# A change to a kernel

A Trainium2 kernel in raw Bass. Each change is traced through the code before it is run; then its result is given, and at the end why.

## The kernel

This version passes the check below. Parts that the changes do not touch are left out, as marked.

~~~python
from contextlib import ExitStack
import numpy as np
import concourse.bass as bass
from concourse import mybir
from concourse.bass import ds
ALU = mybir.AluOpType
ACT = mybir.ActivationFunctionType
F32 = mybir.dt.float32
BF16 = mybir.dt.bfloat16
I32 = mybir.dt.int32
AX = mybir.AxisListType
P = 128
EPS = 1e-5
def wait(eng, sem, value):
    if not (isinstance(value, int) and value <= 0):
        eng.wait_ge(sem, value)
class Steps:
    def __init__(self, eng, sem, unit, per_unit):
        self.eng, self.sem, self.base, self.per_unit, self.n = eng, sem, unit * per_unit, per_unit, 0
    def own(self, instruction):
        instruction.then_inc(self.sem, 1)
        self.n += 1
        self.eng.wait_ge(self.sem, self.base + self.n)
    def end(self):
        assert self.n == self.per_unit, (self.n, self.per_unit)
LN_STEPS = 7
def ln_variance(dve, s, X, stats, mv, ve, T, var_ready, carrier):
    for t in range(T):
        last = dve.bn_stats(stats[:, t, :], X[:, t, :])
    s.own(last)
    dve.memset(carrier, 0.0)
    for t in range(T):
        last = dve.bn_aggr(mv[:, t, :], stats[:, t, :])
    s.own(last)
    dve.tensor_scalar(ve[:, :], mv[:, :, 1], EPS, None, ALU.add).then_inc(var_ready, 1)
def ln_normalise(dve, s, X, HS, mv, ve, sd, rs, T, sd_ready, hs_ready, unit):
    dve.wait_ge(sd_ready, unit + 1)
    s.own(dve.reciprocal(rs[:, :], sd[:, :]))
    s.own(dve.tensor_tensor(sd[:, :], rs[:, :], rs[:, :], ALU.mult))
    s.own(dve.tensor_tensor(sd[:, :], sd[:, :], ve[:, :], ALU.mult))
    s.own(dve.tensor_scalar(sd[:, :], sd[:, :], -0.5, 1.5, ALU.mult, ALU.add))
    s.own(dve.tensor_tensor(rs[:, :], rs[:, :], sd[:, :], ALU.mult))
    for t in range(T):
        last = dve.tensor_scalar(HS[:, t, :], X[:, t, :], mv[:, t, 0:1], rs[:, t:t + 1],
                                 ALU.subtract, ALU.mult)
    last.then_inc(hs_ready, 1)
def region_rows(tokens):
    return tokens + P
def attend_and_route(nc, new_sem, tag, nth, x_in, xr_out, xs, bank, ident, tri, w, scratch, routing, dims,
                     fold):
    B, S, D, H, HD, KPH, E, F = dims
    T, DC, FC = S // P, D // P, F // P
    QUARTERS = 4
# ... lines 54 to 60 stand in the diff
    PER_Q = SC // QUARTERS
    GROUPS = SC // HQ
    SCORE_SCALE = 1.0 / float(np.sqrt(KPH))
    OUT_SCALE = 0.5 * 0.3
    START, END = nth * B, (nth + 1) * B
    A_FRONT, A_SCM, A_POST = LN_STEPS + 3, 3 * QUARTERS, T + 22
    PER_UNIT = SC + QUARTERS
    ROWS = 2 * T * 16
    HALF = 2 * len(TERMS) * 16
    q_scr, k_scr, m_scr = scratch
    ROW, CW, start_row = routing["ROW"], routing["CW"], routing["start_row"]
    def max_slot(q):
        return (q + 1) * PER_Q + min(HQ, SC - (q + 1) * PER_Q) + q
    def score_slot(i):
        return i + sum(1 for q in range(QUARTERS) if i >= (q + 1) * PER_Q + HQ)
    with ExitStack() as ctx:
        def sb(name, shape, dt=F32):
            return ctx.enter_context(nc.sbuf_tensor(f"{tag}_{name}", shape, dt))
        def sem(name):
            return new_sem(f"ffn_{name}")
        X, HS, XR = sb("x", [P, T, D]), sb("hs", [P, T, D]), sb("xr", [P, T, D])
        stats = sb("stats", [P, T, 6])
        mv = sb("mv", [P, T, 2])
        ve, sd, rs = sb("ve", [P, T]), sb("sd", [P, T]), sb("rs", [P, T])
        carrier = sb("carrier", [P, 1])
        hsT = sb("hsT", [P, DC, S])
        qf, kf = sb("qf", [P, S]), sb("kf", [P, S])
# ... lines 88 to 94 stand in the diff
        m3 = sb("m3", [P, T, PARTS, HQ], BF16)
        mT = sb("mT", [PARTS * HQ, S], BF16)
        PT = sb("PT", [P, 8, S])
        PVS = sb("PVS", [P, QUARTERS, S])
        rec = sb("rec", [P, T, H])
        AO = [sb(f"AO{i}", [P, T, H * KPH]) for i in range(2)]
        aoT = sb("aoT", [P, S])
        L = sb("L", [P, T, E])
        pr = sb("pr", [P, T, E])
        small = sb("small", [P, T])
        gt, eq = (qres[:, i * T * E * E:(i + 1) * T * E * E].rearrange("p (t e j) -> p t e j", t=T, e=E) for i in range(2))
        rank = sb("rank", [P, T, E])
        comb = sb("comb", [P, T, E])
        chosen = sb("chosen", [P, T, E], BF16)
        hot, picked = sb("hot", [P, T, 2, E]), sb("picked", [P, T, 2, E])
        row, rows_f, weights = sb("row", [P, T, E]), sb("rows_f", [P, T, 2]), sb("weights", [P, T, 2])
        rows_i = sb("rows_i", [P, T, 2], I32)
        pad_f, pad_i = sb("pad_f", [P, E]), sb("pad_i", [P, E], I32)
        zero_rows = sb("zero_rows", [P, H * KPH])
        zero, half = sb("zero", [P, 1]), sb("half", [P, T])
        pool_carrier = sb("pool_carrier", [P, 1])
        x_loaded, xr_ready, xr_stored = sem("x_loaded"), sem("xr_ready"), sem("xr_stored")
        var_ready, sd_ready, hs_ready = sem("var_ready"), sem("sd_ready"), sem("hs_ready")
        hsT_filled, hsT_ready = sem("hsT_filled"), sem("hsT_ready")
        q_filled, k_filled, v_filled = sem("q_filled"), sem("k_filled"), sem("v_filled")
        q_ready, k_ready, v_ready = sem("q_ready"), sem("k_ready"), sem("v_ready")
        q3_ready, k3_ready = sem("q3_ready"), sem("k3_ready")
        split_stored, half_loaded = sem("split_stored"), [sem(f"half_loaded{i}") for i in range(2)]
        scm_filled, scm_drained = sem("scm_filled"), sem("scm_drained")
        m3_ready, mT_filled = sem("m3_ready"), sem("mT_filled")
        m_stored, m_loaded = sem("m_stored"), [sem(f"m_loaded{q}") for q in range(QUARTERS)]
        sce_filled, probs_ready = sem("sce_filled"), sem("probs_ready")
        pv_used, pvs_ready = sem("pv_used"), sem("pvs_ready")
        pvT_filled, ao_ready = sem("pvT_filled"), sem("ao_ready")
        aoT_filled, aoT_ready = sem("aoT_filled"), sem("aoT_ready")
        router_filled, logits_ready, ex_ready = sem("router_filled"), sem("logits_ready"), sem("ex_ready")
        chosen_ready, prefix_filled, rows_ready, rows_stored = (
            sem("chosen_ready"), sem("prefix_filled"), sem("rows_ready"), sem("rows_stored"))
        pads_ready, pads_stored = sem("pads_ready"), sem("pads_stored")
        dve_front, dve_scm, dve_post, pool_front = sem("dve_front"), sem("dve_scm"), sem("dve_post"), sem("pool_front")
        xr_half = sem("xr_half")
        dve_pads, carried, rows_out = sem("dve_pads"), sem("carried"), sem("rows_out")
        owT_filled, owT_ready = sem("owT_filled"), sem("owT_ready")
        fold_filled, fold_ready = sem("fold_filled"), sem("fold_ready")
# ... lines 139 to 145 stand in the diff
            turn(None, None, START, None)
            if after_first is not None and fold is not None:
                after_first()
            turn(None, START, START + 1, None)
            if after_second is not None and fold is not None:
                after_second()
            turn(START, START + 1, START + 2, None)
            if after_third is not None and fold is not None:
                after_third()
            full = B - 3
            with eng.Fori(0, full // 2) as k:
                for odd in range(2):
                    b = k * 2 + (START + 1 + odd)
                    turn(b, b + 1, b + 2, b - 1, (START + 1 + odd) % 2)
            for b in range(START + 1 + full // 2 * 2, END + 1):
                turn(b if b < END else None, b + 1 if b + 1 < END else None,
                     b + 2 if b + 2 < END else None, b - 1)
        def parity(unit, offset, par):
            if par is not None:
                return (par + offset) % 2
            return unit % 2 if unit is not None else None
        block = ctx.enter_context(nc.Block())
        @block.sync
        def _(sp):
            def load(a):
                sp.dma_start(X[:, :, :], x_in[a - START].rearrange("(t p) d -> p t d", p=P)).then_inc(x_loaded, 16)
            def stack_half(a, half, par, free):
                if free is not None:
                    wait(sp, sce_filled, free)
                if half == 0:
                    sp.wait_ge(split_stored, a * 32 + 32)
                heads = slice(half * H // 2, (half + 1) * H // 2)
                for n, (i, j) in enumerate(TERMS):
                    at = slice(n * KPH, (n + 1) * KPH)
                    for to, source in ((QS[par], q_scr[i]), (KS[par], k_scr[j])):
                        sp.dma_start(to[at, heads, :], source.rearrange("(h k) t -> k h t", k=KPH)[:, heads, :]) \
                          .then_inc(half_loaded[half], 16)
            def maxima(a, q, par):
                sp.wait_ge(scm_drained, a * PER_UNIT + max_slot(q) + 1)
                sp.dma_start(m_scr[q], mT[:, :]).then_inc(m_stored, 16)
                sp.wait_ge(m_stored, (a * QUARTERS + q) * 16 + 16)
                sp.dma_start(QS[par][K_MAX:K_EXP, q * HQ:(q + 1) * HQ, :],
                             m_scr[q].rearrange("(c h) t -> c h t", h=HQ)).then_inc(m_loaded[q], 16)
            def turn(e, s, f, p, par=None):
                par_s, par_f = parity(s, 1, par), parity(f, 0, par)
                if f is not None:
                    sp.wait_ge(xr_ready, f + 1)
                    sp.dma_start(xr_out[f - START].rearrange("(t p) d -> p t d", p=P), XR[:, :, :]).then_inc(xr_stored, 16)
                    wait(sp, half_loaded[1], f * HALF)
                    if not isinstance(f, int) or f + 1 < END:
                        load(f + 1)
                    sp.wait_ge(q3_ready, f + 1)
                    sp.dma_start(q_scr.rearrange("c r t -> r c t"), q3[:, :, :]).then_inc(split_stored, 16)
                    sp.wait_ge(k3_ready, f + 1)
                    sp.dma_start(k_scr.rearrange("c r t -> r c t"), k3[:, :, :]).then_inc(split_stored, 16)
                if s is not None:
# ... lines 202 to 208 stand in the diff
                        maxima(s, q, par_s)
                if f is not None:
                    stack_half(f, 1, par_f, (e + 1) * SC if e is not None else None)
            load(START)
            if fold is not None:
                fold["load"](sp)
            run_turns(sp, turn)
            sp.wait_ge(xr_stored, 16 * END)
            sp.wait_ge(m_stored, 16 * QUARTERS * END)
            sp.wait_ge(split_stored, 32 * END)
            sp.wait_ge(rows_stored, ROWS * END)
            sp.wait_ge(pads_stored, 16 * E * (nth + 1))
        @block.gpsimd
        def _(pool):
# ... lines 223 to 238 stand in the diff
            nothing = zero[:, :].to_broadcast([P, S])
            def residual(a):
                pool.wait_ge(hs_ready, a + 1)
                wait(pool, xr_stored, a * 16)
                pool.tensor_tensor(XR[:, :, :], HS[:, :, :], half[:, :].unsqueeze(2).to_broadcast([P, T, D]),
                                   ALU.mult).then_inc(xr_half, 1)
                pool.wait_ge(xr_half, a + 1)
                pool.tensor_tensor(XR[:, :, :], XR[:, :, :], X[:, :, :], ALU.add).then_inc(xr_ready, 1)
            def split_k(a):
                s = Steps(pool, pool_front, a, 3)
                pool.wait_ge(k_ready, a + 1)
                wait(pool, split_stored, a * 32)
                s.own(pool.tensor_tensor(k3[:, 0, :], kf[:, :], nothing, ALU.add))
                s.own(pool.tensor_tensor(kres[:, :], kf[:, :], k3[:, 0, :], ALU.subtract))
                s.own(pool.tensor_tensor(k3[:, 1, :], kres[:, :], nothing, ALU.add))
                pool.tensor_tensor(k3[:, 2, :], kres[:, :], k3[:, 1, :], ALU.subtract).then_inc(k3_ready, 1)
                s.end()
            def send_rows(a, par):
                pool.wait_ge(ao_ready, (a + 1) * T)
                pool.wait_ge(rows_ready, a + 1)
                pool.wait_ge(rows_out, a + 1)
                pool.tensor_tensor(pool_carrier[:, :], zero[:, :], zero[:, :], ALU.add).then_inc(carried, 1)
                for t in range(T):
                    for n in range(2):
                        pool.indirect_dma_start(
                            out=xs, out_offset=bass.IndirectOffsetOnAxis(ap=rows_i[:, t, n:n + 1], axis=0),
                            in_=AO[par][:, t, :], in_offset=None).then_inc(rows_stored, 16)
                pool.wait_ge(carried, a + 2)
                pool.wait_ge(rows_stored, (a + 1) * ROWS)
                pool.tensor_tensor(pool_carrier[:, :], zero[:, :], zero[:, :], ALU.add).then_inc(rows_out, 1)
            def turn(e, s, f, p, par=None):
                if f is not None:
                    residual(f)
                    split_k(f)
# ... lines 273 to 279 stand in the diff
                pool.tensor_tensor(w["logit_b"][:, :], fold["small"][:, E:2 * E], w["router_b"][:, :],
                                   ALU.add).then_inc(folded, 1)
                pool.tensor_tensor(w["b1"][:, :], w["b1"][:, :], fold["small"][:, 2 * E:], ALU.add).then_inc(folded, 1)
            run_turns(pool, turn, after_second=complete_biases)
            pool.wait_ge(pads_ready, nth + 1)
            for e in range(E):
                pool.indirect_dma_start(
                    out=xs, out_offset=bass.IndirectOffsetOnAxis(ap=pad_i[:, e:e + 1], axis=0),
                    in_=zero_rows[:, :], in_offset=None).then_inc(pads_stored, 16)
        @block.scalar
        def _(act):
            def root(a):
                act.wait_ge(var_ready, a + 1)
                act.activation(sd[:, :], ve[:, :], ACT.Sqrt).then_inc(sd_ready, 1)
            def evacuate_hsT(a):
                for c in range(DC):
                    act.wait_ge(hsT_filled, a * DC + c + 1)
                    act.activation(hsT[:, c, :], SIDE[c], ACT.Copy).then_inc(hsT_ready, 1)
            def evacuate_qk(a):
                wait(act, q3_ready, a)
                act.wait_ge(q_filled, a + 1)
                act.activation(qf[:, :], SIDE[0][:, :], ACT.Identity, bias=w["q_bs"][:, 0:1],
                               scale=SCORE_SCALE).then_inc(q_ready, 1)
                wait(act, k3_ready, a)
                act.wait_ge(k_filled, a + 1)
                act.activation(kf[:, :], SIDE[1][:, :], ACT.Identity, bias=w["k_b"][:, 0:1]).then_inc(k_ready, 1)
            def evacuate_aoT(a):
                act.wait_ge(aoT_filled, a + 1)
                act.activation(aoT[:, :], SIDE[0][:, :], ACT.Copy).then_inc(aoT_ready, 1)
            def router_exp(a):
                act.wait_ge(logits_ready, a + 1)
                act.activation(L[:, :, :], L[:, :, :], ACT.Exp).then_inc(ex_ready, 1)
            def pv_out(a, q):
                if q == 0:
                    wait(act, pvT_filled, a * T)
                act.wait_ge(pv_used, a * SC + (q + 1) * PER_Q)
                act.activation(PVS[:, q, :], PVB[:, :], ACT.Copy).then_inc(pvs_ready, 1)
            FRONT = {0: root, 4: evacuate_hsT, 5: evacuate_qk}
            POST = {3: evacuate_aoT, 7: router_exp}
            def turn(e, s, f, p, par=None):
                for g in range(GROUPS):
                    if e is not None:
                        for i in range(g * HQ, (g + 1) * HQ):
                            act.wait_ge(sce_filled, e * SC + i + 1)
                            wait(act, pv_used, e * SC + i - 7)
                            act.activation(PT[:, i % 8, :], SCE[i % 2][:, :], ACT.Exp).then_inc(probs_ready, 1)
                    if f is not None and g in FRONT:
                        FRONT[g](f)
                    if p is not None and g in POST:
                        POST[g](p)
                    if e is not None and g % HQ == 0 and g >= HQ:
                        pv_out(e, g // HQ - 1)
                if e is not None:
                    pv_out(e, QUARTERS - 1)
            def evacuate_folds():
                act.wait_ge(owT_filled, 1)
                act.activation(fold["owT"][:, :, :].rearrange("p c k -> p (c k)"), SCE[0][:, 0:D], ACT.Copy).then_inc(owT_ready, 1)
                for e in range(E):
                    act.wait_ge(fold_filled, e + 1)
                    act.activation(w["w1"][:, e * F:(e + 1) * F], SCE[(e + 1) % 2][:, 0:F], ACT.Copy).then_inc(fold_ready, 1)
                act.wait_ge(small_filled, 1)
                act.activation(fold["small"][:, :], PVB[:, 0:E * (2 + FC)], ACT.Copy).then_inc(small_ready, 1)
            run_turns(act, turn, after_first=evacuate_folds)
        @block.vector
        def _(dve):
            def evacuate_v(a, par, n):
                if n == 0:
                    wait(dve, pv_used, (a - 1) * SC)
                    dve.wait_ge(v_filled, a + 1)
                for t in (2 * n, 2 * n + 1):
                    last = dve.tensor_tensor(V[par][:, t, :, 0:KPH],
                                             SIDE[1][:, t * P:(t + 1) * P].rearrange("p (h k) -> p h k", k=KPH),
                                             w["v_b"][:, :].rearrange("p (h k) -> p h k", k=KPH), ALU.add)
                if n == 1:
                    last.then_inc(v_ready, 1)
            def variance(a, s, n):
                if n == 0:
                    dve.wait_ge(x_loaded, a * 16 + 16)
                    ln_variance(dve, s, X, stats, mv, ve, T, var_ready, carrier[:, :])
            def normalise(a, s, n):
# ... lines 360 to 385 left out
            def evacuate_mT(a, q):
                dve.wait_ge(mT_filled, a * QUARTERS + q + 1)
                wait(dve, m_stored, (a * QUARTERS + q) * 16)
                dve.tensor_copy(mT[:, :], SCM[max_slot(q) % 3].bitcast(BF16)[0:PARTS * HQ, 0:S]).then_inc(scm_drained, 1)
            def divide(ts):
                def piece(a, s, n, par):
                    for t in ts[n - 2:n - 1] if n >= 2 else ():
                        dve.wait_ge(pvT_filled, a * T + t + 1)
                        out = SIDE[t % 2][:, :].rearrange("p (h c) -> p h c", c=PV_W)
                        s.own(dve.reciprocal(rec[:, t, :], out[:, :, KPH]))
                        dve.tensor_tensor(AO[par][:, t, :].rearrange("p (h k) -> p h k", k=KPH), out[:, :, 0:KPH],
                                          rec[:, t, :].unsqueeze(2).to_broadcast([P, H, KPH]),
# ... lines 398 to 491 left out
            for i in range(2):
                last = dve.memset(V[i][:, :, :, KPH:KPH + 1], 1.0)
# ... lines 494 to 502 left out
        def _(pe):
# ... lines 504 to 578 left out
            def score_for_max(a, i, par):
# ... lines 580 to 584 left out
                pe.matmul(SCM[n % 3][:, :], QS[par][0:K_MAX, h, t * P:(t + 1) * P], KS[par][0:K_MAX, h, :],
# ... lines 586 to 595 left out
            def score(a, i, par):
# ... lines 597 to 601 left out
                pe.matmul(SCE[i % 2][:, :], KS[par][0:K_EXP, h, t * P:(t + 1) * P], QS[par][0:K_EXP, h, :],
# ... lines 603 to 668 left out
        def sb(name, shape, dt=F32):
            return ctx.enter_context(nc.sbuf_tensor(f"{tag}_{name}", shape, dt))
# ... lines 671 to 716 left out
def experts(nc, new_sem, tag, nth, xs, ys, bank, ident, w, loaded, load_rest, routing, dims, NT):
    B, S, D, H, HD, KPH, E, F = dims
# ... lines 719 to 724 left out
        def sb(name, shape, dt=F32):
            return ctx.enter_context(nc.sbuf_tensor(f"{tag}_{name}", shape, dt))
# ... lines 727 to 845 left out
def combine(nc, new_sem, tag, nth, xr, ys, x_out, routing, dims):
    B, S, D = dims[0:3]
    T = S // P
# ... lines 849 to 852 left out
        def sb(name, shape, dt=F32):
            return ctx.enter_context(nc.sbuf_tensor(f"{tag}_{name}", shape, dt))
# ... lines 855 to 937 left out
def attention_pass(nc, new_sem, tag, xr, ys, x_mid, x_out, bank, ident, ident_b, w, load, routing,
                   B, S, D, H, DK, LSEG):
    T, DC, NSEG, PAIRS = S // P, D // P, S // LSEG, H // 2
    HK = H * DK
# ... lines 942 to 957 left out
    with ExitStack() as ctx:
        def sb(name, shape, dt=F32):
            return ctx.enter_context(nc.sbuf_tensor(f"{tag}_{name}", shape, dt))
# ... lines 961 to 969 left out
        hsT = sb("hsT", [P, DC, S])
        qk = [sb(f"qk{i}", [P, QK, S]) for i in range(2)]
        sqk = [sb(f"sqk{i}", [P, QK, S]) for i in range(2)]
        low = sb("low", [P, 2, S])
        sk = sb("sk", [P, T, HK])
        V = [sb(f"V{i}", [P, T, H, VW]) for i in range(2)]
        MEM = [sb(f"MEM{i}", [P, NSEG, PAIRS, VW]) for i in range(2)]
        SS = sb("SS", [P, 2, H, LSEG])
        mx, rr = sb("mx", [P, H]), sb("rr", [P, H])
        PB = [sb(f"PB{i}", [P, H, P]) for i in range(2)]
        PBT = sb("PBT", [P, H, P])
# ... lines 981 to 998 left out
        init = sem("init")
        INIT = 10
# ... lines 1001 to 1038 left out
        def _(pool):
            for i in range(2):
                pool.memset(V[i][:, :, :, DK:VW], 1.0).then_inc(init, 1)
                pool.memset(MEM[i][:, 0, :, 0:DK], 0.0).then_inc(init, 1)
                pool.memset(MEM[i][:, 0, :, DK:VW], 1.0 / DK).then_inc(init, 1)
            for i in range(2):
                pool.memset(PB[i][:, :, :], 0.0).then_inc(init, 1)
            pool.memset(zero[:, :], 0.0).then_inc(init, 1)
            pool.memset(pool_carrier[:, :], 0.0).then_inc(init, 1)
# ... lines 1048 to 1060 left out
            pool.wait_ge(init, INIT)
# ... lines 1062 to 1064 left out
        def _(act):
# ... lines 1066 to 1120 left out
            act.wait_ge(init, INIT)
# ... lines 1122 to 1126 left out
        def _(dve):
# ... lines 1128 to 1169 left out
            def probabilities(t, g, s):
# ... lines 1171 to 1174 left out
                for n in range(2):
                    half = slice(n * LSEG, (n + 1) * LSEG)
                    last = dve.tensor_tensor(PB[t % 2][half, :, half], SS[half, t % 2, :, :],
                                             rr[half, :].unsqueeze(2).to_broadcast([LSEG, H, LSEG]), ALU.mult)
# ... lines 1179 to 1239 left out
            dve.wait_ge(init, INIT)
# ... lines 1241 to 1253 left out
        def _(pe):
# ... lines 1255 to 1267 left out
            def score(t, g, par):
# ... lines 1269 to 1271 left out
                for h in range(H):
# ... lines 1273 to 1279 left out
            def recall(t, g, par):
                wait(pe, am_read, g)
                carry(AMB[0])
                for h in range(H):
# ... lines 1284 to 1298 left out
            def weigh(t, g, par):
                pe.wait_ge(pbT_ready, (g + 1) * 2)
                for h in range(H):
# ... lines 1302 to 1311 left out
            def item(kind, i, n, par):
# ... lines 1313 to 1336 left out
                if kind == "mem":
# ... lines 1338 to 1342 left out
                    for h in range(H):
# ... lines 1344 to 1369 left out
            pe.wait_ge(init, INIT)
            pe.wait_ge(la_loaded, 80)
            run_turns(pe, turn)
def macaron(nc, x, Wq, Wk, Wv, betas, Wo, q_w, q_b, k_w, k_b, v_w, v_b, o_w, o_b,
            router_w, router_b, w1, b1, w2, b2, out):
    B, S, D = x.shape
    E, _, F = w1.shape
    H = 16
    LAT = k_w.shape[1]
    KPH, HD = LAT // H, D // H
# ... lines 1380 to 1382 left out
    TOKENS = B * S
# ... lines 1384 to 1386 left out
    with ExitStack() as ctx:
        def sb(name, shape, dt=F32):
            return ctx.enter_context(nc.sbuf_tensor(name, shape, dt))
# ... lines 1390 to 1397 left out
        w = {
# ... lines 1399 to 1406 left out
            "rung": sb("rung", [P, B * S // P + 1]), "tile": sb("tile", [P, NT]),
        }
        x1 = nc.dram_tensor("x1", (B, S, D), F32, kind="Internal").ap()
        x2 = nc.dram_tensor("x2", (B, S, D), F32, kind="Internal").ap()
        xr = nc.dram_tensor("xr", (B, S, D), F32, kind="Internal").ap()
# ... lines 1412 to 1415 left out
        scratch = [nc.dram_tensor(n, s, BF16, kind="Internal").ap() for n, s in
                   (("q_parts", (3, P, S)), ("k_parts", (3, P, S)), ("m_parts", (4, 3 * H // 4, S)))]
# ... lines 1418 to 1420 left out
        def load_and_make():
            with ExitStack() as inner:
# ... lines 1423 to 1438 left out
                QB = 16 * (len(plain) + H)
                @block.sync
                def _(sp):
                    sp.dma_start(q_full[:, :, :], q_w.rearrange("(c p) n -> p c n", p=P)).then_inc(q_full_loaded, 16)
                    for h in range(H):
                        sp.dma_start(w["q_bs"][h * KPH:(h + 1) * KPH, :],
                                     q_b[h * HD:h * HD + KPH].rearrange("(p one) -> p one", one=1)).then_inc(loaded, 16)
# ... lines 1446 to 1465 left out
                def _(dve):
# ... lines 1467 to 1473 left out
                    for c in range(DC):
                        dve.tensor_copy(w["q_w"][:, c, :].rearrange("p (h k) -> p h k", k=KPH),
                                        q_full[:, c, :].rearrange("p (h x) -> p h x", x=HD)[:, :, 0:KPH]).then_inc(made, 1)
                    dve.wait_ge(loaded, QB)
                    dve.tensor_scalar(w["q_bs"][:, :], w["q_bs"][:, :], 1.0 / float(np.sqrt(KPH)), None,
                                      ALU.mult).then_inc(made, 1)
                    dve.wait_ge(made, 5 + DC + 1)
        dims = (B, S, D, H, HD, KPH, E, F)
# ... lines 1482 to 1521 left out
        with ExitStack() as inner:
# ... lines 1523 to 1532 left out
            attention_pass(nc, sem, "la", xr, ys, x1, x2, bank, ident, w["ident_b"], la, load_la, routing, B, S, D, AH, ADK, LSEG)
# ... lines 1534 to 1554 left out
~~~

## The check

Each version is built for the chip and then run in the instruction-level simulator with its race detector on. The run must end, and the outputs must be finite and agree with the reference within bounds. A version can fail by a data race, a semaphore race, a deadlock, NaN or inf, wrong values, a read of memory that it has not written, or a refusal by the build. The simulator fills memory that was never written with NaN and refuses most reads of bytes that still belong to an earlier tile.

## Change 1, to the kernel above

~~~diff
--- before.py
+++ after.py
@@ -54,7 +54,7 @@
     HQ = H // QUARTERS
     PARTS = 3
     TERMS = [(0, 0), (1, 0), (2, 0), (0, 1), (1, 1), (0, 2)]
-    K_MAX = 96
+    K_MAX = len(TERMS) * KPH
     K_EXP = K_MAX + PARTS
     PV_W = 32
     SC = H * T
@@ -88,7 +88,7 @@
         qres, kres = sb("qres", [P, S]), sb("kres", [P, S])
         q3, k3 = sb("q3", [P, PARTS, S], BF16), sb("k3", [P, PARTS, S], BF16)
         QS = [sb(f"QS{i}", [K_EXP, H, S], BF16) for i in range(2)]
-        KS = [sb(f"KS{i}", [K_EXP, H, S], BF16) for i in range(2)]
+        KS = [sb(f"KS{i}", [P // 2, H, S], BF16) for i in range(2)]
         V = [sb(f"V{i}", [P, T, H, PV_W]) for i in range(2)]
         M = sb("M", [P, T, H])
         mres = sb("mres", [P, T, HQ])
@@ -139,7 +139,7 @@
         wide_ready = sem("wide_ready")
         small_filled, small_ready, folded = sem("small_filled"), sem("small_ready"), sem("folded")
         init = sem("init")
-        N_INIT = 9
+        N_INIT = 5
         INIT = N_INIT * (nth + 1)
         SCE, SIDE, PVB, SCM = bank[0:2], bank[2:4], bank[4], bank[5:8]
         def run_turns(eng, turn, after_first=None, after_second=None, after_third=None):
@@ -202,7 +202,7 @@
                     maxima(s, 0, par_s)
                 if f is not None:
                     if e is None:
-                        sp.wait_ge(init, INIT if s is not None else INIT - 3)
+                        sp.wait_ge(init, INIT if s is not None else INIT - 1)
                     stack_half(f, 0, par_f, e * SC + SC // 2 if e is not None else None)
                 if s is not None:
                     for q in range(1, QUARTERS):
@@ -223,16 +223,13 @@
             pool.memset(half[:, :], 0.5).then_inc(init, 1)
             pool.memset(zero[:, :], 0.0).then_inc(init, 1)
             pool.memset(zero_rows[:, :], 0.0).then_inc(init, 1)
-            def prepare_stacks(i, done):
-                pool.memset(QS[i][0:K_MAX, :, :], 0.0).then_inc(init, 1)
-                pool.memset(KS[i][0:K_MAX, :, :], 0.0).then_inc(init, 1)
-                pool.wait_ge(init, INIT - N_INIT + done + 2)
-                pool.memset(KS[i][K_MAX:K_EXP, :, :], 1.0).then_inc(init, 1)
-                pool.wait_ge(init, INIT - N_INIT + done + 3)
+            def prepare_ones(i):
+                pool.memset(KS[i][:, :, :], 1.0).then_inc(init, 1)
             if fold is not None:
                 pool.tensor_copy(fold["o_b_wide"][:, :, :], w["o_b"][:, :].unsqueeze(2).to_broadcast([P, DC, P])) \
                     .then_inc(wide_ready, 1)
-            prepare_stacks(0, 3)
+            prepare_ones(0)
+            pool.wait_ge(init, INIT - N_INIT + 3)
             if nth == 0:
                 pool.memset(pool_carrier[:, :], 0.0).then_inc(carried, 1)
                 pool.memset(AO[0][:, 0, 0:1], 0.0).then_inc(rows_out, 1)
@@ -273,7 +270,7 @@
                 if p is not None:
                     send_rows(p, parity(p, 1, par))
                 if s is None and p is None:
-                    prepare_stacks(1, 6)
+                    prepare_ones(1)
             def complete_biases():
                 pool.wait_ge(small_ready, 1)
                 pool.wait_ge(fold["b_loaded"], 16)
~~~

### Trace

1. The hunks in order.
 - Hunk 1: `K_MAX` goes from 96 to `len(TERMS) * KPH`, and `K_EXP = K_MAX + PARTS` follows it. These index `QS`, `KS`, the maxima DMA and both score matmuls.
 - Hunk 2: `KS[i]` gets `P // 2` = 64 partitions instead of `K_EXP`.
 - Hunk 3: `N_INIT` goes from 9 to 5. `INIT` follows.
 - Hunk 4: the SP wait in the first turn goes from `INIT - 3` to `INIT - 1`.
 - Hunk 5: `prepare_stacks` becomes `prepare_ones`, one memset of all of `KS[i]`. The zero fill of `QS` and two self-waits go, and a wait for `INIT - N_INIT + 3` comes.
 - Hunk 6: the later call becomes `prepare_ones(1)`.

2. The value of KPH. `q_scr` has shape (3, P, S), and `source.rearrange("(h k) t -> k h t", k=KPH)[:, heads, :]` must give H = 16 heads. `q_bs` is filled from rows `h * KPH` upwards, and `qf` is [128, S]. Together these give 16*KPH = 128, so KPH = 8. Then K_MAX = 48 and K_EXP = 51. KS with 64 partitions holds rows 0..50, and QS with `K_EXP` = 51 partitions holds them exactly.

3. Does anything now read rows of QS that nobody writes, with the zero memset gone? `at = slice(n * KPH, (n + 1) * KPH)` for n = 0..5 gives 0:8, 8:16, ..., 40:48. Rows 0..47 are therefore all written. Half 0 covers heads 0..7 and half 1 covers heads 8..15, each over the full S. Rows 48..50 of QS come from `maxima`: `QS[par][K_MAX:K_EXP, q * HQ:(q + 1) * HQ, :]` for q = 0..3, heads 0:4, 4:8, 8:12, 12:16. The source "(c h) t -> c h t" with h = 4 over 12 rows gives c = 3, which matches 48:51. `score_for_max` reads `0:K_MAX` and `score` reads `0:K_EXP`, so no unwritten padding is read. The old rows 48..95 were zero times zero, so the sum is unchanged.

4. Rows 48..50 of KS. These must be 1.0. `pool.memset(KS[i][:, :, :], 1.0)` writes 0..63, and the DMAs then overwrite only 0..47. Nothing else printed writes 48..50 of KS, so the ones stay for every later unit. Rows 51..63 are never read.

5. Legality of the operands. The old ones memset started at partition 96. A memset at 48 would start inside a quadrant, but the new one starts at 0 and covers 64 partitions. The DMA destination at partitions 48:51 is reached through dim 0, as the Trainium skill's SBUF page requires. The matmul operands start at partition 0 with 48 and 51 contraction rows, and both sides of each matmul have equal counts. The smaller height may use a shorter row tile. The Trainium skill's PSUM page warns of two TensorE writes from different row tiles into one bank. All these operands start at row 0, so the score matmuls do not land in disjoint row groups of each other. The surrounding transposes and PV matmuls are left out; the printed operands show no second row start.

6. Counting `init`. The increments are `half` 1, `zero` 2, `zero_rows` 3, KS[0] 4 and KS[1] 5. The old sum was 3 + 3 + 3 = 9, which equals the old constant, so no unseen instruction increments it. The new sum is 5 = N_INIT. For nth = 1 the base is 5: INIT = 10, the pool waits for 8, and SP waits for 9 and then 10. All are reachable. Waits on `init` in left-out lines cannot be checked.

7. Does SP overwrite KS[0] before its memset lands? In turn 0, e and s are None, so SP waits for INIT - 1 = 4 and then runs `stack_half(START, 0, ...)`; half 1 follows on the same sequencer. Value 4 must mean KS[0] is done. Could KS[1]'s increment stand in for KS[0]'s, since the pool no longer waits for KS[0] itself? `prepare_ones(1)` comes at the end of the pool's turn 0, after `residual` and `split_k`. The Trainium skill states that GpSimd is strict FIFO per Q7 and that an instruction completes only when all eight cores are done. Each core finishes its share of KS[0] before its share of KS[1], so KS[1] cannot complete before KS[0]. The first four increments are the first four memsets, and the suspicion closes.

8. KS[1]. In turn 1, s = START and f = START + 1, so SP waits for INIT = 5 before `stack_half(f, 0, par_f, ...)`, with par_f the other parity. `maxima(s, 0, par_s)` runs earlier in that turn, but it touches only QS, which the pool no longer writes. If START were odd the stacks swap: turn 0 would then load KS[1] with the wait at 4 only. The old `INIT - 3` made the same assumption of an even START; START = 0 in the first call, and nth*B for nth = 1 is even if B is. B is not printed. The old code's wait covered only stack 0 as well, so an odd START would have raced there with stack 1's memset; the passing run settles that.

9. Waits that went with the removed block. The pool's old wait for 6 also covered `half`, `zero` and `zero_rows` for its own reads. The new wait for `INIT - N_INIT + 3` = 3 stands after four issued memsets. By the FIFO argument of step 7, three increments are the first three. `residual` reads `half`, `split_k` reads `zero` through `nothing`, and the pad DMAs read `zero_rows`: all three are covered. The pool itself never reads KS. `pool_carrier` and `AO[0]` are separate tensors.

10. Cycle check. SP's wait for 5 needs the pool to pass `residual(START)` and `split_k(START)`. SP has already waited for `xr_ready` and `k3_ready` of that unit in turn 0, so those are done. KS[1]'s memset needs nothing more, and no cycle arises.

11. PE reads of the ones. PE's first reads of a stack sit behind `half_loaded`, whose DMAs SP issues after the `init` wait; the exact PE wait lines are left out and unaltered. The order memset, init, SP, DMA, `half_loaded` carries over to rows 48..50. `stack_half` for later units is guarded by `sce_filled`, unaltered, and `HALF = 2 * len(TERMS) * 16` = 192 is unaltered.

12. Weighing. No certain fault was found. The riskiest access is the SP DMA into KS[0] rows 0..47 over the memset of all 64 rows. It closes on `sp.wait_ge(init, INIT if s is not None else INIT - 1)`, with the pool's increments in queue order. What remains is a detector that treats partial counts of the pool's increments more strictly, and left-out uses of `init`. The forecast is a pass.

Verdict before the run: it passes the check (chance of passing: 84 in 100).

### Result

The version passed the check. It also gave the right result on a Trainium2 chip.

## Why change 1 passed

A near version failed with a data race:

~~~text
RaceCondition: Single-core race (core 0)
READ(f1_half) without proper synchronization with prior op WRITE(f1_half) which is Pool instruction #16, but this READ is only synchronized with Pool instructions through #15.
Prior Instruction I-558 :  PL Memset out=[dt.float32@f1_half_set:[[4, 128], [1, 4]]] mode=Const constant=1056964608  update:S[ffn_init]++1
Current Instruction I-566 :  PL TensorTensor wait:S[ffn_hs_ready]>=1 out=[dt.float32@f1_xr_set:[[1024, 128], [1, 1024]]] in=[dt.float32@f1_hs_set:[[1024, 128], [1, 1024]], dt.float32@f1_half_set:[[4, 128], [1, 4], [0, 256]]] op=AluOpType.mult  update:S[ffn_xr_half]++1
~~~

From that version to this one:

~~~diff
--- before.py
+++ after.py
@@ -230,4 +230,5 @@
                     .then_inc(wide_ready, 1)
             prepare_ones(0)
+            pool.wait_ge(init, INIT - N_INIT + 3)
             if nth == 0:
                 pool.memset(pool_carrier[:, :], 0.0).then_inc(carried, 1)
~~~

The place where it could most easily have broken is the Pool's own read of `half`. The change removes `prepare_stacks`, whose `pool.wait_ge(init, INIT - N_INIT + done + 2)` also made the Pool see its earlier memsets finished: with `done` = 3 that was 5, then 6. In its place stands `pool.wait_ge(init, INIT - N_INIT + 3)`, which covers the memsets of `half`, `zero` and `zero_rows`.

The near version differs by that one line. Its message names the pair: the `f1_half` memset I-558, which does `S[ffn_init]++1`, and the multiply I-566 in `residual`, which waits only for `S[ffn_hs_ready]>=1`. The read was "only synchronized with Pool instructions through #15", while the memset is #16.

The rule, from the message, is that queue order on Pool does not by itself order a write before a read. The Trainium skill's GPSIMD page says the same of silicon where a different core wrote the partitions; here both operands start at partition 0.

The stacks hold by count: `KPH` = 8 gives `K_MAX` = 48 and `K_EXP` = 51, the DMAs fill `QS` rows 0 to 50, and one memset sets `KS` rows 48 to 50 to 1.0.

The trace in hindsight. The forecast was right. Step 9 decided it: it found that the removed waits also served the Pool's own reads and that the value 3 covers `half`, `zero` and `zero_rows`. Step 3 closed the removed zero fill.

Step 12 calls the DMA into `KS[0]` the "riskiest access"; the near version's run shows the `half` read racing once the new wait is gone.

Steps 7 and 9 leaned on Pool completing its memsets in order, argued from per-core FIFO; the simulator's pass accepts the counts 4 and 3. Step 8's parity of `B` rests on an unprinted value, and steps 5, 6 and 11 left matmul lines, other `init` waits and PE waits unseen; the pass shows none of these fails in the simulator, and the chip run gave the right result.

To carry over. When a block of Pool memsets with self-waits is removed, list which other Pool-written buffers those waits covered, and check that a remaining Pool wait or an explicit drain covers them before the Pool reads them.
